# A change to a kernel

A Trainium2 kernel in Tile for eight cores. Each change is traced through the code before it is run; then its result is given, and at the end why.

## The reference

~~~python
import numpy as np
import jax
import jax.numpy as jnp
def _softmax(x, axis=-1):
    return jax.nn.softmax(x, axis=axis)
def _gelu(x):
    return jax.nn.gelu(x, approximate=True)
def _silu(x):
    return jax.nn.silu(x)
def _sigmoid(x):
    return jax.nn.sigmoid(x)
def _layernorm(x, axis=-1, eps=1e-05):
    m = jnp.mean(x, axis=axis, keepdims=True)
    v = jnp.var(x, axis=axis, keepdims=True)
    return (x - m) / jnp.sqrt(v + eps)
def _scatter_add(tgt, idx, src, axis=0):
    return tgt.at[idx].add(src)
def _segment_sum(src, seg, n):
    return jax.ops.segment_sum(src, seg, n)
kernel_name = 'mk_adaln_d1_jaxref_r8_ee359a'
def setup_float32(seed: int=0):
    np.random.seed(seed)
    _w = jnp.asarray
    def _L0_attn_setup():
        import jax, jax.numpy as jnp
        import numpy as np
        HIDDEN = 512
        NHQ = 32
        NHKV = 8
        HEAD_DIM = HIDDEN // NHQ
        THETA = 10000.0
        def _rope(x, theta_base):
            b, h, s, d = x.shape
            inv_freq = 1.0 / theta_base ** (jnp.arange(0, d, 2, dtype=jnp.float32)[:d // 2] / d)
            freqs = jnp.arange(s, dtype=jnp.float32)[:, None] * inv_freq[None, :]
            cos = jnp.cos(freqs).astype(x.dtype)
            sin = jnp.sin(freqs).astype(x.dtype)
            x1, x2 = (x[..., :d // 2], x[..., d // 2:])
            return jnp.concatenate([x1 * cos - x2 * sin, x2 * cos + x1 * sin], axis=-1)
        key = jax.random.key(0)
        ks = jax.random.split(key, 5)
        std = 1.0 / np.sqrt(HIDDEN)
        x = jax.random.normal(ks[0], (2, 256, HIDDEN), dtype=jnp.float32)
        Wq = jax.random.normal(ks[1], (HIDDEN, HIDDEN), dtype=jnp.float32) * std
        Wk = jax.random.normal(ks[2], (HIDDEN, NHKV * HEAD_DIM), dtype=jnp.float32) * std
        Wv = jax.random.normal(ks[3], (HIDDEN, NHKV * HEAD_DIM), dtype=jnp.float32) * std
        Wo = jax.random.normal(ks[4], (HIDDEN, HIDDEN), dtype=jnp.float32) * std
        return {'x': x, 'Wq': Wq, 'Wk': Wk, 'Wv': Wv, 'Wo': Wo}
    _L0_attn_in = _L0_attn_setup()
    def _L0_ffn_setup():
        import jax, jax.numpy as jnp
        import numpy as np
        M = 512
        K = 512
        def _make_2to4_mask(key, shape):
            scores = jax.random.normal(key, shape)
            g = scores.reshape(shape[0], shape[1] // 4, 4)
            rank = jnp.argsort(jnp.argsort(-jnp.abs(g), axis=-1), axis=-1)
            return (rank < 2).reshape(shape).astype(jnp.float32)
        key = jax.random.key(0)
        k_x, k_w12, k_b12, k_w3, k_b3, k_m = jax.random.split(key, 6)
        x = jax.random.normal(k_x, (4, 256, K), dtype=jnp.float32)
        w12_dense = jax.random.normal(k_w12, (2 * M, K), dtype=jnp.float32) * (1.0 / np.sqrt(K))
        mask12 = _make_2to4_mask(k_m, (2 * M, K))
        w12 = w12_dense * mask12
        b12 = jax.random.normal(k_b12, (2 * M,), dtype=jnp.float32) * 0.01
        w3 = jax.random.normal(k_w3, (M, M), dtype=jnp.float32) * (1.0 / np.sqrt(M))
        b3 = jax.random.normal(k_b3, (M,), dtype=jnp.float32) * 0.01
        return {'x': x, 'w12': w12, 'b12': b12, 'w3': w3, 'b3': b3}
    _L0_ffn_in = _L0_ffn_setup()
    _L0_c = _w((lambda *s: np.random.randn(*s).astype(np.float32) * 0.05)(4, 512))
    _L0_wmod = _w((lambda *s: np.random.randn(*s).astype(np.float32) * 0.05)(512, 6 * 512) * 512 ** (-0.5))
    _d = {'L0_attn_x': _L0_attn_in['x'], 'L0_attn_Wq': _L0_attn_in['Wq'], 'L0_attn_Wk': _L0_attn_in['Wk'], 'L0_attn_Wv': _L0_attn_in['Wv'], 'L0_attn_Wo': _L0_attn_in['Wo'], 'L0_ffn_w12': _L0_ffn_in['w12'], 'L0_ffn_b12': _L0_ffn_in['b12'], 'L0_ffn_w3': _L0_ffn_in['w3'], 'L0_ffn_b3': _L0_ffn_in['b3'], 'L0_c': _L0_c, 'L0_wmod': _L0_wmod}
    _x0 = _d['L0_attn_x']
    _d['L0_attn_x'] = jax.random.normal(jax.random.fold_in(jax.random.key(0), 1), (4, 256, 512), dtype=_x0.dtype)
    del _x0
    return _d
def reference_float32(L0_attn_x, L0_attn_Wq, L0_attn_Wk, L0_attn_Wv, L0_attn_Wo, L0_ffn_w12, L0_ffn_b12, L0_ffn_w3, L0_ffn_b3, L0_c, L0_wmod):
    def _L0_attn_ref(x, Wq, Wk, Wv, Wo):
        import jax, jax.numpy as jnp
        import numpy as np
        HIDDEN = 512
        NHQ = 32
        NHKV = 8
        HEAD_DIM = HIDDEN // NHQ
        THETA = 10000.0
        def _rope(x, theta_base):
            b, h, s, d = x.shape
            inv_freq = 1.0 / theta_base ** (jnp.arange(0, d, 2, dtype=jnp.float32)[:d // 2] / d)
            freqs = jnp.arange(s, dtype=jnp.float32)[:, None] * inv_freq[None, :]
            cos = jnp.cos(freqs).astype(x.dtype)
            sin = jnp.sin(freqs).astype(x.dtype)
            x1, x2 = (x[..., :d // 2], x[..., d // 2:])
            return jnp.concatenate([x1 * cos - x2 * sin, x2 * cos + x1 * sin], axis=-1)
        b, s, _ = x.shape
        q_per_kv = NHQ // NHKV
        q = (x @ Wq).reshape(b, s, NHQ, HEAD_DIM).transpose(0, 2, 1, 3)
        k = (x @ Wk).reshape(b, s, NHKV, HEAD_DIM).transpose(0, 2, 1, 3)
        v = (x @ Wv).reshape(b, s, NHKV, HEAD_DIM).transpose(0, 2, 1, 3)
        q = _rope(q, THETA)
        k = _rope(k, THETA)
        qg = q.reshape(b, NHKV, q_per_kv, s, HEAD_DIM)
        scores = jnp.einsum('bkgqd,bkmd->bkgqm', qg, k) / np.sqrt(HEAD_DIM)
        causal = jnp.tril(jnp.ones((s, s), dtype=bool))
        scores = jnp.where(causal, scores, -jnp.inf)
        attn = jax.nn.softmax(scores, axis=-1)
        out = jnp.einsum('bkgqm,bkmd->bkgqd', attn, v)
        out = out.reshape(b, NHQ, s, HEAD_DIM).transpose(0, 2, 1, 3).reshape(b, s, HIDDEN)
        return out @ Wo
    def _L0_ffn_ref(x, w12, b12, w3, b3):
        import jax, jax.numpy as jnp
        import numpy as np
        M = 512
        K = 512
        def _make_2to4_mask(key, shape):
            scores = jax.random.normal(key, shape)
            g = scores.reshape(shape[0], shape[1] // 4, 4)
            rank = jnp.argsort(jnp.argsort(-jnp.abs(g), axis=-1), axis=-1)
            return (rank < 2).reshape(shape).astype(jnp.float32)
        x12 = jnp.einsum('bsk,mk->bsm', x, w12) + b12
        x1, x2 = jnp.split(x12, 2, axis=-1)
        x4 = jax.nn.silu(x1) * x2
        return jnp.einsum('bsm,nm->bsn', x4, w3) + b3
    x = L0_attn_x
    mod = (_silu(L0_c) @ L0_wmod).reshape(L0_c.shape[0], 6, 1, -1)
    sa, ca, ga, sb, cb, gb = (mod[:, 0], mod[:, 1], mod[:, 2], mod[:, 3], mod[:, 4], mod[:, 5])
    ga = (2 * (ga >= 0) - 1) * jnp.maximum(jnp.abs(ga), 0.25)
    gb = (2 * (gb >= 0) - 1) * jnp.maximum(jnp.abs(gb), 0.25)
    h = _layernorm(x, axis=-1) * (1 + ca) + sa
    x = x + ga * _L0_attn_ref(h, L0_attn_Wq, L0_attn_Wk, L0_attn_Wv, L0_attn_Wo)
    h = _layernorm(x, axis=-1) * (1 + cb) + sb
    x = x + gb * _L0_ffn_ref(h, L0_ffn_w12, L0_ffn_b12, L0_ffn_w3, L0_ffn_b3)
    return x
_drawn_inputs = setup_float32
def setup_float32(seed=0):
    import zlib
    import numpy as np
    out = dict(_drawn_inputs(seed))
    spreads = {}
    factors = {'L0_ffn_b12': 31.453, 'L0_ffn_b3': 23.24}
    for name, (base, spread) in spreads.items():
        noise = np.random.default_rng([zlib.crc32(name.encode()), seed]).standard_normal(out[name].shape)
        drawn = base * np.exp(spread * noise) if base else spread * noise
        out[name] = jnp.asarray(drawn.astype(out[name].dtype))
    for name, factor in factors.items():
        out[name] = (out[name] * factor).astype(out[name].dtype)
    return out
def setup_inputs():
    return {k: jnp.asarray(v).astype(jnp.bfloat16) for k, v in setup_float32(0).items()}
def reference(**inputs):
    out = reference_float32(**{k: v.astype(jnp.float32) for k, v in inputs.items()})
    return jax.tree.map(lambda v: v.astype(jnp.bfloat16), out)
~~~

## The kernel

This version passes the check below.

~~~python
import numpy as np
import ml_dtypes
import concourse.bass as bass
from concourse import mybir
from concourse.libnrt import (
    TRN2_NUM_CORES_PER_NODE,
    PhysicalAddress,
    get_dma_mask_from_physical,
    logical_to_physical_core_id,
)
A = mybir.ActivationFunctionType
O = mybir.AluOpType
BF = mybir.dt.bfloat16
F32 = mybir.dt.float32
CORES = ("core_a", "core_b", "hbm")
GROUPS = [list(range(8))]
def input_shard_spec():
    return {
        "L0_attn_x": (("core_a", "core_b"), None, None),
        "L0_ffn_w12": (CORES, None),
        "L0_ffn_w3": (CORES, None),
        "L0_wmod": (None, CORES),
    }
def _consts():
    inv = 1.0 / 10000.0 ** (np.arange(0, 16, 2) / 16.0)
    rot = np.zeros((128, 128), np.float32)
    for j in range(4):
        b = 32 * j
        for r in range(8):
            for a, c in ((r, r), (r + 24, r), (r + 8, r + 8), (r + 16, r + 8),
                         (r + 8, r + 16), (r + 16, r + 16), (r, r + 24), (r + 24, r + 24)):
                rot[b + a, b + c] = 1.0
    perm = np.zeros((2, 128, 256), np.float32)
    rest = np.zeros((2, 128, 256 + 128 + 128), np.float32)
    for h in range(2):
        order = [np.arange(64) + 64 * blk for blk in (h, 1 - h, 3 - h, 2 + h)]
        t0 = np.concatenate(order[:2])
        t1 = np.concatenate(order[2:])
        tok = np.concatenate([t0, t1])
        ang = tok[None, :] * inv[:, None]
        cos, sin = np.cos(ang), np.sin(ang)
        rest[h, :, 0:256] = np.tile(np.concatenate([cos, cos, sin, -sin], 0), (4, 1))
        for k, t in enumerate((t0, t1)):
            perm[h, t - 128 * k, 128 * k + np.arange(128)] = 1.0
            rest[h, :, 256 + 64 * k:320 + 64 * k] = t[:, None] <= t[None, :64]
        rest[h, :, 384:512] = rot
    return perm.astype(ml_dtypes.bfloat16), rest.astype(ml_dtypes.bfloat16)
def kernel(tc, ins, outs):
    E = mybir.EngineType
    with (
        tc.sbuf_pool(name="sb", bufs=1) as sb,
        tc.psum_pool(name="ps", bufs=1) as ps,
        tc.manual_schedule(engines={E.PE, E.Activation, E.DVE, E.Pool, E.SP}),
    ):
        _body(tc, ins, outs, sb, ps)
def _body(tc, ins, outs, sb, ps):
    nc = tc.nc
    E = mybir.EngineType
    pe, dve, act, pool, sp = nc.tensor, nc.vector, nc.scalar, nc.gpsimd, nc.sync
    ins = {k: v[tuple(slice(None) for _ in v.shape)] for k, v in ins.items()}
    x, out = ins["L0_attn_x"], outs[0][:, :, :]
    cperm, crest = _consts()
    cperm = nc.inline_tensor(cperm, name="adaln_perm")
    crest = nc.inline_tensor(crest, name="adaln_rest")
    def T(name, shape, dt=BF, **kw):
        return sb.tile(shape, dt, name=name, **kw)
    def S(name, dt=F32):
        return ps.tile([128, 2, 512 if dt is F32 else 1024], dt, tag="S", bufs=2, name=name)
    def OB(name, shape, dt=F32):
        return ps.tile(list(shape), dt, tag="o", bufs=2, name=name)
    def TB(name, shape, dt=F32):
        return ps.tile(list(shape), dt, tag="t", bufs=2, name=name)
    ones = T("ones", [128, 512])
    onef = T("onef", [128, 1], F32)
    eps = T("eps", [128, 1], F32)
    vz = T("vz", [128, 2, 8, 48])
    oz = T("oz", [128, 48])
    every = T("every", [128, 7, 512])
    ident = T("ident", [128, 128])
    sel = T("sel", [8, 8, 128])
    c16 = T("c16", [16, 128])
    wm = T("wm", [128, 4, 384])
    xt = [T(f"x{k}", [128, 512]) for k in range(2)]
    pmt = T("pmt", [128, 256])
    cst = T("cst", [128, 512])
    wk = T("wk", [128, 4, 128])
    wv = T("wv", [128, 4, 128])
    wq = [T(f"wq{s}", [128, 4, 256]) for s in range(2)]
    wo = T("wo", [128, 4, 512])
    w12s = T("w12s", [128, 512])
    w3s = T("w3s", [64, 512])
    b12 = T("b12", [1, 1024])
    b3 = T("b3", [1, 512])
    kp = "(c p) f -> p c f"
    wmd = ins["L0_wmod"].rearrange(kp, p=128)
    wqd = ins["L0_attn_Wq"].rearrange(kp, p=128)
    sp.dma_start(out=xt[0][:], in_=x[0, 0:128, :])
    sp.dma_start(out=xt[1][:], in_=x[0, 128:256, :])
    pool.dma_start(out=c16[:], in_=ins["L0_c"].rearrange("b (c p) -> (b c) p", p=128))
    sp.dma_start(out=wm[:, 0:2], in_=wmd[:, 0:2])
    sp.dma_start(out=wm[:, 2:4], in_=wmd[:, 2:4])
    pid = sp.partition_id()
    h01 = pid % 2
    sp.dma_start(out=pmt[:], in_=cperm[bass.ds(h01, 1), :, :].rearrange("o p f -> (o p) f"))
    sp.dma_start(out=wq[0][:], in_=wqd[:, :, 0:256])
    act.preload_act_table(A.Silu)
    rope = cst[:, 0:256]
    mask = [cst[:, 256:320], cst[:, 320:384]]
    rotP = cst[:, 384:512]
    perm = [pmt[:, 0:128], pmt[:, 128:256]]
    dve.memset(ones[:].bitcast(mybir.dt.int32), 0x3F803F80)
    dve.memset(vz[:].bitcast(F32), 0.0)
    dve.memset(oz[:].bitcast(F32), 0.0)
    dve.memset(oz[:, 16:32], 1.0)
    pool.affine_select(out=ident[:], in_=ones[:, 0:128], pattern=[[-1, 128]], compare_op=O.is_equal,
                       fill=0.0, base=0, channel_multiplier=1)
    pool.dma_start(out=wk[:], in_=ins["L0_attn_Wk"].rearrange(kp, p=128))
    pool.memset(eps[:], 1e-5)
    pool.memset(onef[:], 1.0)
    b3g = T("b3g", [128, 512])
    row0 = T("row0", [128, 128])
    pool.memset(b3g[:].bitcast(F32), 0.0)
    pool.memset(row0[:].bitcast(F32), 0.0)
    pool.memset(row0[0:1, :], 1.0)
    pool.memset(every[:].bitcast(F32), 0.0)
    dve.tensor_copy(sel[:], ident[0:8, 0:8].unsqueeze(2).to_broadcast([8, 8, 128]))
    early = S("early")
    def warm(n, cols=512):
        for _ in range(n):
            pe.matmul(early[:, 0, 0:cols], ones[:, 0:128], ones[:, 0:cols], start=True, stop=True)
    warm(5)
    sc16 = T("sc16", [16, 128])
    sct = T("sct", [128, 4, 4])
    act.activation(sc16[:], c16[:], A.Silu)
    act.preload_act_table_set("natural_log_exp_and_others")
    warm(1)
    pct = TB("pct", (128, 16), BF)
    pe.transpose(pct[:], sc16[:], ident[0:16, 0:16])
    mv = [T(f"mv{k}", [128, 2], F32) for k in range(3)]
    rs = [T(f"rs{k}", [128, 1], F32) for k in range(3)]
    rs01 = T("rs01", [128, 2], F32)
    hn = [[T(f"hn{k}{b}", [128, 256]) for b in range(2)] for k in range(2)]
    xc = [T(f"xc{k}", [128, 256], F32) for k in range(2)]
    def stats(k, srcs):
        st = T(f"st{k}", [128, len(srcs), 6], F32)
        for i, src in enumerate(srcs):
            dve.bn_stats(st[:, i, :], src)
        dve.bn_aggr(mv[k][:], st[:].rearrange("p n s -> p (n s)"))
    st = T("st", [128, 2, 6], F32)
    mv01 = T("mv01", [128, 2, 2], F32)
    dve.bn_stats(st[:, 0, :], xt[0][:])
    dve.bn_stats(st[:, 1, :], xt[1][:])
    dve.bn_aggr(mv01[:, 0, :], st[:, 0, :])
    dve.tensor_copy(sct[:], pct[:].rearrange("p (b c) -> p c b", b=4))
    dve.bn_aggr(mv01[:, 1, :], st[:, 1, :])
    def center(k):
        dve.tensor_scalar(xc[k][:], xt[k][:, 256:512], mv01[:, k, 0:1], None, op0=O.subtract)
    center(0)
    warm(1)
    warm(1, 128)
    pm = TB("pm", (128, 3, 4))
    def pm_mm(k):
        for j in range(3):
            pe.matmul(pm[:, j, :], wm[:, k, 128 * j:128 * (j + 1)], sct[:, k, :], start=k == 0 and j == 0, stop=k == 3,
                      skip_group_check=True)
    pm_mm(0)
    pm_mm(1)
    pm_mm(2)
    pm_mm(3)
    warm(1)
    warm(1, 256)
    wk2 = T("wk2", [128, 4, 8, 2, 16])
    wk5 = wk[:].rearrange("p c (g d) -> p c g d", g=8)
    msend = T("msend", [128, 8, 3], F32)
    dve.tensor_copy(msend[:].rearrange("p (b h) j -> p b h j", h=2),
                    pm[:].rearrange("p j b -> p b j").unsqueeze(2).to_broadcast([128, 4, 2, 3]))
    center(1)
    dve.tensor_copy(cst[0:1, 0:1], msend[0:1, 0, 0:1])
    act.activation(rs01[:], mv01[:, :, 1], A.Ln, bias=eps[:, 0:1])
    act.activation(rs01[:], rs01[:], A.Exp, scale=-0.5)
    for k in range(2):
        dve.tensor_scalar(hn[k][0][:], xt[k][:, 0:256], mv01[:, k, 0:1], rs01[:, k:k + 1], op0=O.subtract, op1=O.mult)
    act.activation(hn[0][1][:], xc[0][:], A.Copy, scale=rs01[:, 0:1])
    act.activation(hn[1][1][:], xc[1][:], A.Copy, scale=rs01[:, 1:2])
    sp.dma_start(out=cst[:], in_=crest[bass.ds(h01, 1), :, :].rearrange("o p f -> (o p) f"))
    sp.dma_start(out=wq[1][:], in_=wqd[:, :, 256:512])
    sp.dma_start(out=wv[:], in_=ins["L0_attn_Wv"].rearrange(kp, p=128))
    sp.dma_start(out=w12s[:], in_=ins["L0_ffn_w12"])
    sp.dma_start(out=w3s[:], in_=ins["L0_ffn_w3"])
    wod = ins["L0_attn_Wo"].rearrange("(s a i d) f -> s i a d f", s=2, a=8, i=2, d=16)
    for s in range(2):
        for i in range(2):
            sp.dma_start(out=wo[:, 2 * s + i, :], in_=wod[s, i])
    sp.dma_start(out=b12[:], in_=ins["L0_ffn_b12"].unsqueeze(0))
    sp.dma_start(out=b3[:], in_=ins["L0_ffn_b3"].unsqueeze(0))
    modr = T("modr", [128, 8, 3], F32)
    with tc.collective(replica_groups=GROUPS, shared_outs=[modr[:]], sems=1) as cc:
        (recv,) = cc.sems
        inc = cc.remote_dma_broadcast_einops(modr[:], msend[:], remote_sem=recv, rearrange="R p S f -> S p R f")
        pool.tensor_copy(wk2[:], wk5.unsqueeze(3).to_broadcast([128, 4, 8, 2, 16]))
        cc.wait_inc(recv, inc, acquire=[modr[:]])
    mod = modr[:].rearrange("p r j -> p (r j)")
    sa, ca, ga, sb_, cb, gb = (mod[:, 4 * i:4 * i + 4] for i in range(6))
    wq2 = T("wq2", [128, 4, 2, 4, 4, 2, 16])
    wq6 = [w[:].rearrange("p c (j i d) -> p c i j d", j=4, i=4) for w in wq]
    wkd = wk2[:].rearrange("p c (s j) a d -> p c s (j a d)", s=2)
    wqd_ = wq2[:].rearrange("p c s i j a d -> p c s i (j a d)")
    def dupq(eng, c, s):
        eng.tensor_copy(wq2[:, c, s], wq6[s][:, c].unsqueeze(3).to_broadcast([128, 4, 4, 2, 16]))
    forder = (0, 2, 1, 3)
    phf = [None] * 4
    for f in forder:
        phf[f] = (OB if f % 2 == 0 else TB)("phT", (128, 256), BF)[:]
    for f in (0, 1, 2, 3):
        for k in range(2):
            pe.transpose(phf[f][:, 128 * k:128 * (k + 1)], hn[k][f // 2][:, 128 * (f % 2):128 * (f % 2) + 128],
                         perm[k])
    warm(1, 256)
    ca1 = T("ca1", [128, 4], F32)
    hT = T("hT", [128, 4, 256])
    dve.tensor_scalar(ca1[:], ca, 1.0, None, op0=O.add)
    cb1 = T("cb1", [128, 4], F32)
    sg = T("sg", [128, 2, 4], F32)
    ab = T("ab", [128, 2, 4], F32)
    gc = T("gc", [128, 8])
    gT = T("gT", [8, 128])
    gbc = []
    gab = mod.rearrange("p (k f) -> p k f", f=4)[:, 2:6:3, :]
    def mod_h(eng, f, t=slice(0, 256)):
        if eng is act:
            act.activation(hT[:, f, t], phf[f][:, t], A.Identity, scale=ca1[:, f:f + 1], bias=sa[:, f:f + 1])
        else:
            dve.tensor_scalar(hT[:, f, t], phf[f][:, t], ca1[:, f:f + 1], sa[:, f:f + 1], op0=O.mult, op1=O.add)
    def gate_rows(n, where):
        pg = where("pg", (128, 512))
        for f in range(4):
            pe.matmul(pg[:, 128 * f:128 * (f + 1)], sel[:, 4 * n + f, :], gT[:], start=True, stop=True)
        g = T(f"gbc{n}", [128, 512])
        gbc.append(g)
        return lambda eng: (eng.copy if eng is act else eng.tensor_copy)(g[:], pg[:])
    mod_h(dve, 0)
    mod_h(act, 2)
    mod_h(dve, 1)
    mod_h(dve, 3)
    dupq(pool, 1, 0)
    dupq(dve, 0, 0)
    act.copy(wq2[:, 2, 0], wq6[0][:, 2].unsqueeze(3).to_broadcast([128, 4, 4, 2, 16]))
    dupq(pool, 3, 0)
    pool.tensor_scalar(cb1[:], cb, 1.0, None, op0=O.add)
    kcs = T("kcs", [128, 2, 256])
    krT = T("krT", [128, 2, 256])
    qT = [T(f"qT{s}", [128, 4, 128]) for s in range(2)]
    qown = hT[:].rearrange("p c (k t) -> p c k t", k=2)[:, :, :, 0:64]
    rq = rope.rearrange("p (k t) -> p k t", k=2)[:, :, 0:64].unsqueeze(1).to_broadcast([128, 2, 2, 64])
    pk = [None, None]
    pq = [[None, None], [None, None]]
    zorder = (0, 1, 2, 3)
    def k_mm(s):
        pk[s] = OB("pk", (128, 256))
        for n, c in enumerate(forder):
            pe.matmul(pk[s][:], wkd[:, c, s], hT[:, c, :], start=n == 0, stop=n == 3)
    def k_rope(s):
        dve.tensor_tensor(kcs[:, s, :], pk[s][:], rope, op=O.mult)
    def k_rot(s):
        pr = OB("pr", (128, 256))
        pe.matmul(pr[:], rotP, kcs[:, s, :], start=True, stop=True)
        if s:
            dve.tensor_copy(krT[:, s, :], pr[:])
        else:
            act.copy(krT[:, s, :], pr[:])
    def q_mm(s, b, ap, parts=(0, 1)):
        for i in parts:
            for n, c in enumerate(forder):
                pe.matmul(ap[:, 128 * i:128 * i + 128].rearrange("p (k t) -> p k t", k=2), wqd_[:, c, s, 2 * b + i],
                          qown[:, c], start=n == 0, stop=n == 3)
        pq[s][b] = ap
    def q_rope(s, b):
        dve.tensor_tensor(qT[s][:, 2 * b:2 * b + 2, :].rearrange("p i (k t) -> p i k t", k=2),
                          pq[s][b].rearrange("p (i k t) -> p i k t", i=2, k=2), rq, op=O.mult)
    k_mm(0)
    k_rope(0)
    pqa = S("pqa")
    q_mm(0, 0, pqa[:, 0, 0:256])
    q_rope(0, 0)
    q_mm(0, 1, early[:, 1, 0:256], (0,))
    k_rot(0)
    q_mm(0, 1, early[:, 1, 0:256], (1,))
    dve.tensor_scalar(sg[:], gab, 0.0, 0.5, op0=O.is_ge, op1=O.subtract)
    q_rope(0, 1)
    dve.tensor_tensor(ab[:], gab, sg[:], op=O.mult)
    dupq(dve, 2, 1)
    dve.scalar_tensor_tensor(gc[:].rearrange("p (k f) -> p k f", k=2), ab[:], 0.125, sg[:], op0=O.max, op1=O.mult)
    k_mm(1)
    dupq(dve, 3, 1)
    k_rope(1)
    et = {}
    oT = T("oT", [128, 2, 256])
    lnl = T("lnl", [128, 2, 256], F32)
    def scores0(u):
        s, j0 = divmod(2 * u, 4)
        t0 = S("t0")
        for d in range(2):
            j = j0 + d
            r = slice(32 * j, 32 * j + 32)
            pe.matmul(t0[:, d, :], krT[r, s, 0:128], qT[s][r], start=True, stop=True, tile_position=(32 * j, 0))
        e0 = T("e0", [128, 8, 128], bufs=4)
        act.activation(e0[:].rearrange("p (d i) t -> p d (i t)", d=2), t0[:], A.Exp, scale=0.25)
        et[u] = [e0]
    def scores1(u):
        s, j0 = divmod(2 * u, 4)
        t1 = [TB("t1", (128, 256)) for _ in range(2)]
        for d in range(2):
            j = j0 + d
            r = slice(32 * j, 32 * j + 32)
            pe.matmul(t1[d][:], krT[r, s, 128:256], qT[s][r, :, 64:128], start=True, stop=True,
                      tile_position=(32 * j, 0))
        e1 = T("e1", [128, 8, 64], bufs=4)
        for d in range(2):
            act.activation(e1[:, 4 * d:4 * d + 4, :].rearrange("p i t -> p (i t)"), t1[d][:], A.Exp, scale=0.25)
        et[u].append(e1)
    def mask0(u, eng=dve):
        e0 = et[u][0]
        eng.tensor_tensor(e0[:, :, 0:64], e0[:, :, 0:64], mask[0].unsqueeze(1).to_broadcast([128, 8, 64]), op=O.mult)
    def mask1(u, eng=dve, d=slice(0, 8)):
        e1 = et[u][1][:, d, :]
        eng.tensor_tensor(e1, e1, mask[1].unsqueeze(1).to_broadcast([128, d.stop - d.start, 64]), op=O.mult)
    def pvs(s, kts=(0, 1), ws=(0, 1), hhs=(0, 1)):
        for kt in kts:
            for w in ws:
                for hh in hhs:
                    z = slice(16 - 16 * hh, 48 - 16 * hh)
                    for j in range(4):
                        ek = et[2 * s + j // 2][kt]
                        o = oL[s][w][32 * j:32 * j + 32, :].rearrange("p (i q) -> p i q", i=2)
                        i0 = 4 * (j % 2) + 2 * hh
                        lhsT = oz[:, z] if w else vz[:, kt, 4 * s + j, z]
                        pe.matmul(o[:, :, 64:128] if kt else o, lhsT, ek[:, i0:i0 + 2, :],
                                  start=kt == 0 and hh == 0 and (s == 1 or w == 0), stop=kt == 1 and hh == 1,
                                  tile_position=(0, 32 * j), skip_group_check=True)
    def log_sum(s):
        act.activation(lnl[:, s, :], oL[s][1], A.Ln)
    def norm(s):
        rl = T("rl", [128, 256], F32, bufs=2)
        for i in range(2):
            c = slice(128 * i, 128 * i + 128)
            act.activation(rl[:, c], lnl[:, s, c], A.Exp, scale=-1.0)
            dve.tensor_tensor(oT[:, s, c], oL[s][0][:, c], rl[:, c], op=O.mult)
    def check_sq(s):
        pool.tensor_tensor(sq[:, s, :], lnl[:, s, :], lnl[:, s, :], op=O.mult)
    def check_exp(s):
        act.activation(sq[:, s, :], sq[:, s, :], A.Exp, scale=0.022, accum_out=okc[:, s:s + 1])
    wog = T("wog", [128, 4, 512])
    w3g = T("w3g", [128, 4, 512])
    bcol = T("bcol", [128, 8], F32)
    for c in range(2):
        dupq(pool, c, 1)
    scores0(0)
    scores1(0)
    scores0(1)
    pgt = OB("pgt", (8, 128), BF)
    pe.transpose(pgt[:], gc[:], ident[:])
    dve.tensor_scalar(gT[:], pgt[:], 4.0, None, op0=O.mult)
    gdram = nc.dram_tensor("gate_row", (512,), BF)[:]
    sp.dma_start(out=gdram.rearrange("(f p) -> f p", f=4), in_=gT[4:8, :])
    gbc1 = (T("gbc1", [128, 512]))
    sp.dma_start(out=gbc1[:], in_=gdram.unsqueeze(0).to_broadcast([128, 512]))
    pq1 = [OB("pq1", (128, 256)), None]
    q_mm(1, 0, pq1[0][:])
    q_rope(1, 0)
    k_rot(1)
    mask0(0, pool)
    pq1[1] = S("pq1")
    q_mm(1, 1, pq1[1][:, 0, 0:256])
    q_rope(1, 1)
    scores1(1)
    mask1(0, pool)
    gate_rows(0, OB)(dve)
    scores0(2)
    pv = OB("pv", (128, 2, 128))
    for k in range(2):
        for c in range(4):
            pe.matmul(pv[:, k, :], hT[:, c, 128 * k:128 * (k + 1)], wv[:, c, :], start=c == 0, stop=c == 3)
    scores1(2)
    scores0(3)
    mask0(1)
    mask1(1)
    dve.tensor_copy(vz[:, :, :, 16:32], pv[:].rearrange("p k (g d) -> p k g d", g=8))
    mask0(2)
    pw = OB("pw", (128, 768), BF)
    for c in range(4):
        pe.transpose(pw[:, 128 * c:128 * (c + 1)], w12s[:, 128 * c:128 * (c + 1)], ident[:])
    for c in range(4):
        pe.transpose(pw[:, 512 + 64 * c:512 + 64 * (c + 1)], w3s[:, 128 * c:128 * (c + 1)], ident[0:64, 0:64])
    for c in range(2):
        pool.tensor_tensor(wog[:, c, :], wo[:, c, :], gbc[0][:], op=O.mult)
    wsend = T("wsend", [128, 768])
    dve.tensor_copy(wsend[:], pw[:])
    wall = T("wall", [128, 8, 768])
    gather = tc.collective(replica_groups=GROUPS, shared_outs=[wall[:]], sems=1)
    gcc = gather.__enter__()
    wsent = gcc.remote_dma_broadcast_einops(wall[:], wsend[:], remote_sem=gcc.sems[0], repeat="R p f -> S p R f")
    w12T = wall[:, :, 0:512].rearrange("p r (c m) -> p r c m", c=4)
    w3T = wall[:, :, 512:768].rearrange("p r (c n) -> p r c n", c=4)
    for c in range(2, 3):
        pool.tensor_tensor(wog[:, c, :], wo[:, c, :], gbc[0][:], op=O.mult)
    def w3_gate(eng, c):
        eng.tensor_tensor(w3g[:, c, :].rearrange("p (r n) -> p r n", r=8), w3T[:, :, c, :],
                          gbc1[:].rearrange("p (r n) -> p r n", r=8), op=O.mult)
    oLt = [OB("oL", (128, 2, 256)) for _ in range(2)]
    oL = [[oLt[0][:, 0, :], oLt[0][:, 1, :]], [oLt[1][:, 0, :], S("l1")[:, 0, 0:256]]]
    mask1(2)
    scores1(3)
    pvs(0)
    px = [TB("px", (128, 256)) for _ in range(2)]
    def x_mm(px):
        for b in range(2):
            pe.matmul(px[b][0:64, :], perm[0][:, 0:64], xt[0][:, 256 * b:256 * (b + 1)], start=True, stop=False,
                      skip_group_check=True)
            pe.matmul(px[b][64:128, :], perm[1][:, 0:64], xt[1][:, 256 * b:256 * (b + 1)], start=True, stop=False,
                      skip_group_check=True)
    def wo_mm(px, c, stop=False, bs=(0, 1)):
        for b in bs:
            pe.matmul(px[b][:], oT[:, c // 2, 128 * (c % 2):128 * (c % 2) + 128], wog[:, c, 256 * b:256 * (b + 1)],
                      start=False, stop=stop, skip_group_check=True)
    okc = T("okc", [128, 2], F32)
    bad = T("bad", [1, 1], mybir.dt.int32)
    sq = T("sq", [128, 2, 256], F32)
    pc = []
    def check_sum():
        pc.append(OB("pc", (1, 1)))
        for s in range(2):
            pe.matmul(pc[0][:], okc[:, s:s + 1], onef[:], start=s == 0, stop=s == 1)
    def check_flag():
        dve.tensor_scalar(bad[:], pc[0][:], 3.7e32, 0.0, op0=O.is_le, op1=O.is_equal)
        return nc.values_load(bad[0:1, 0:1], engines=[E.PE, E.Activation, E.DVE], min_val=0, max_val=1)
    mask0(3)
    for d in range(2):
        mask1(3, d=slice(4 * d, 4 * d + 4))
    dve.tensor_tensor(wog[:, 3, :], wo[:, 3, :], gbc[0][:], op=O.mult)
    pvs(1, (0,), (1,))
    pvs(1, (0,), (0,), (0,))
    log_sum(0)
    pvs(1, (1,), (1,))
    pvs(1, (0,), (0,), (1,))
    norm(0)
    dve.tensor_tensor(b3g[0:1, :], b3[:], gbc1[0:1, :], op=O.mult)
    check_sq(0)
    log_sum(1)
    pvs(1, (1,), (0,))
    x_mm(px)
    wo_mm(px, 0)
    wo_mm(px, 1)
    norm(1)
    check_exp(0)
    check_sq(1)
    check_exp(1)
    for b in range(2):
        wo_mm(px, 2, bs=(b,))
        wo_mm(px, 3, True, bs=(b,))
    gcc.wait_inc(gcc.sems[0], wsent, acquire=[wall[:]])
    gather.__exit__(None, None, None)
    for c in range(3):
        w3_gate(pool, c)
    def safe_attention():
        pmx = TB("pmx", (128, 128), BF)
        nm = T("nm", [128, 256], F32)
        pe.transpose(pmx[:], cst[:, 256:384], ident[:])
        dve.memset(nm[0:64, 128:256], -1e30)
        dve.memset(nm[64:128, 0:128], 0.0)
        dve.tensor_scalar(nm[0:64, 0:128], pmx[0:64, :], 1.0, 1e30, op0=O.subtract, op1=O.mult)
        dve.tensor_scalar(nm[64:128, 128:256], pmx[64:128, :], 1.0, 1e30, op0=O.subtract, op1=O.mult)
        on = T("on", [128, 2, 2, 4, 2, 16])
        for h in range(32):
            s, j, hh, ii = h // 16, h // 4 % 4, h // 2 % 2, h % 2
            r = slice(32 * j, 32 * j + 32)
            p = S("psafe")
            pe.matmul(p[:, 0, 0:256], qT[s][r, h % 4, :], krT[r, s, :], start=True, stop=True,
                      tile_position=(32 * j, 0))
            sm = T("sm", [128, 256], F32, bufs=2)
            mx = T("mx", [128, 1], F32, bufs=2)
            ls = T("ls", [128, 1], F32, bufs=2)
            es = T("es", [128, 256], bufs=2)
            eT = T("eT", [128, 2, 128], bufs=2)
            dve.tensor_tensor(sm[:], p[:, 0, 0:256], nm[:], op=O.add)
            dve.reduce_max(mx[:], sm[:], axis=mybir.AxisListType.X)
            dve.tensor_scalar(mx[:], mx[:], -0.25, None, op0=O.mult)
            act.activation(es[:], sm[:], A.Exp, scale=0.25, bias=mx[:, 0:1], accum_out=ls[:])
            pT = TB("pT", (128, 2, 128), BF)
            for kt in range(2):
                pe.transpose(pT[:, kt, :], es[:, 128 * kt:128 * kt + 128], ident[:])
            dve.tensor_copy(eT[:], pT[:])
            po = OB("po", (128, 16))
            for kt in range(2):
                pe.matmul(po[:], eT[:, kt, :], vz[:, kt, 4 * s + j, 16:32], start=kt == 0, stop=kt == 1)
            dve.reciprocal(ls[:], ls[:])
            dve.tensor_scalar(on[:, s, ii, j, hh, :], po[:], ls[:, 0:1], None, op0=O.mult)
        for s in range(2):
            for ii in range(2):
                pT = TB("pT", (128, 2, 128), BF)
                pe.transpose(pT[:, 0, :], on[:, s, ii].rearrange("p j h d -> p (j h d)"), ident[:])
                dve.tensor_copy(oT[:, s, 128 * ii:128 * ii + 128], pT[:, 0, :])
    res = T("res", [128, 512])
    def rest(px, guarded):
        pz0 = S("pz")
        pza = S("pz")
        def warm2(n, cols=512):
            for _ in range(n):
                pe.matmul(pz0[:, 0, 0:cols], ones[:, 0:128], ones[:, 0:cols], start=True, stop=True)
        warm2(1)
        flag = None
        if guarded:
            check_sum()
            pb = OB("pb", (128, 16), BF)
            for r in range(8):
                pe.transpose(pb[:, 2 * r:2 * r + 1], b12[0:1, 128 * r:128 * (r + 1)], ident[0:1, 0:1])
        warm2(4)
        h2 = T("h2", [128, 512])
        stats(2, [px[b][:] for b in range(2)])
        act.activation(rs[2][:], mv[2][:, 1:2], A.Ln, bias=eps[:, 0:1])
        act.activation(rs[2][:], rs[2][:], A.Exp, scale=-0.5)
        h2T = T("h2T", [128, 4, 128])
        if guarded:
            flag = check_flag()
            dve.tensor_copy(bcol[:], pb[:, 0:16:2])
        act.preload_act_table(A.Silu)
        for b in range(2):
            dve.tensor_scalar(h2[:, 256 * b:256 * b + 256], px[b][:], mv[2][:, 0:1], rs[2][:, 0:1], op0=O.subtract,
                              op1=O.mult)
        ph2 = OB("ph2", (128, 2, 128), BF)
        pf2 = [ph2[:, 0, :], ph2[:, 1, :], OB("ph2", (128, 128), BF)[:], pza[:, 0, 0:64].bitcast(BF)]
        def z_mm(u, i, cs=range(4)):
            for c in cs:
                pe.matmul(pz[u][i], w12T[:, u + 4 * i, c, :], h2T[:, c, :], start=c == 0, stop=c == 3,
                          skip_group_check=True)
        for b in range(2):
            for f in (2 * b, 2 * b + 1):
                pe.transpose(pf2[f], h2[:, 128 * f:128 * (f + 1)], ident[:])
            pe.matmul(px[b][:], row0[:], b3g[:, 256 * b:256 * b + 256], start=False, stop=False,
                      skip_group_check=True)
        for f in zorder:
            if f == 3:
                act.activation(h2T[:, f, :], pf2[f], A.Identity, scale=cb1[:, f:f + 1], bias=sb_[:, f:f + 1])
            else:
                dve.tensor_scalar(h2T[:, f, :], pf2[f], cb1[:, f:f + 1], sb_[:, f:f + 1], op0=O.mult, op1=O.add)
        if guarded:
            w3_gate(dve, 3)
        x4T = T("x4T", [128, 4, 128])
        sil = [T(f"sil{u}", [128, 128], F32) for u in range(4)]
        def silu(u):
            act.activation(sil[u][:], pz[u][0], A.Silu, bias=bcol[:, u:u + 1])
        def x4(u):
            dve.scalar_tensor_tensor(x4T[:, u, :], pz[u][1], bcol[:, u + 4:u + 5], sil[u][:], op0=O.add, op1=O.mult)
        def w3_mm(u, b):
            pe.matmul(px[b][:], x4T[:, u, :], w3g[:, u, 256 * b:256 * b + 256], start=False, stop=u == 3,
                      skip_group_check=True)
        pz = [[pz0[:, i, 0:128] for i in range(2)], [OB("pz", (128, 128))[:] for _ in range(2)]]
        for c in range(2):
            z_mm(0, 0, (c,))
            z_mm(0, 1, (c,))
        z_mm(1, 0, (0, 1))
        for c in range(2, 4):
            z_mm(0, 0, (c,))
            z_mm(0, 1, (c,))
        silu(0)
        x4(0)
        z_mm(1, 0, (2, 3))
        silu(1)
        z_mm(1, 1)
        x4(1)
        pz += [[pza[:, 0, 0:128], OB("pz", (128, 128))[:]], [pza[:, 1, 0:128], OB("pz", (128, 128))[:]]]
        z_mm(2, 0)
        z_mm(3, 0)
        silu(2)
        silu(3)
        z_mm(2, 1)
        x4(2)
        z_mm(3, 1)
        x4(3)
        for u, b in ((0, 0), (1, 0), (0, 1), (2, 0), (1, 1), (3, 0), (2, 1), (3, 1)):
            w3_mm(u, b)
        dve.tensor_copy(res[:, 0:256], px[0][:])
        act.copy(res[:, 256:512], px[1][:])
        return flag
    flag = rest(px, True)
    with tc.If(flag > 0):
        safe_attention()
        px = [TB("px", (128, 256)) for _ in range(2)]
        x_mm(px)
        for c in range(4):
            wo_mm(px, c, c == 3)
        rest(px, False)
    pieces = [slice(0, 32), slice(32, 64), slice(64, 96), slice(96, 128)]
    with tc.collective(replica_groups=GROUPS, shared_outs=[every[:]], sems=len(pieces)) as cc:
        recv = cc.sems
        for arm in tc.SwitchCoreId([E.Pool], n=2 * TRN2_NUM_CORES_PER_NODE):
            rank = arm.logical % 8
            root = logical_to_physical_core_id(arm.logical - rank, arm.node_id_4, trn_type="TRN2")
            if rank:
                pa = PhysicalAddress.from_phys(root)
                mask_e = get_dma_mask_from_physical(arm.pa.phys, root)
                for n, p in enumerate(pieces):
                    cc.remote_dma(every[p, rank - 1, :], res[p, :], remote_sem=recv[n], pid=pa.pnc,
                                  routing_id=pa.rid, dma_engine_mask=mask_e)
            else:
                cc.wait_entry_barrier(synchronizes=[])
                total = 0
                for r in range(1, 8):
                    src = logical_to_physical_core_id(arm.logical + r, arm.node_id_4, trn_type="TRN2")
                    total += bin(get_dma_mask_from_physical(src, root)).count("1")
                for n, p in enumerate(pieces):
                    cc.wait_inc(recv[n], total, acquire=[every[p]])
    sp.dma_start(out=out[0, 0:64, :], in_=res[0:64, :])
    sp.dma_start(out=out[0, 192:256, :], in_=res[64:128, :])
    def store(eng, odd, n):
        p = pieces[n]
        row = p.start + (64 if odd else (128 if p.start >= 64 else 0))
        eng.dma_start(out=out[0 if odd else 1:4, row:row + p.stop - p.start, :].rearrange("b p f -> p b f"),
                      in_=every[p, 0 if odd else 1:7:2, :])
    store(act, True, 0)
    store(pool, False, 0)
    store(sp, True, 1)
    store(pool, False, 1)
    store(act, True, 2)
    store(pool, False, 2)
    store(sp, True, 3)
    store(act, False, 3)
~~~

## The check

Each version is built for the chip and then run in the instruction-level simulator with its race detector on. The run must end, and the outputs must be finite and agree with the reference within bounds. A version can fail by a data race, a semaphore race, a deadlock, NaN or inf, wrong values, a read of memory that it has not written, or a refusal by the build. The simulator fills memory that was never written with NaN and refuses most reads of bytes that still belong to an earlier tile. Tile gives a tile its slot at its first write; tiles of one tag take their slots in the order in which the code first writes them, while other ready work may be reordered; a deadlock over slots is found when the kernel is built.

## Change 1, to the kernel above

~~~diff
--- before.py
+++ after.py
@@ -553,21 +553,15 @@
         def w3_mm(u, b):
             pe.matmul(px[b][:], x4T[:, u, :], w3g[:, u, 256 * b:256 * b + 256], start=False, stop=u == 3,
                       skip_group_check=True)
-        pz = [[pz0[:, i, 0:128] for i in range(2)], [OB("pz", (128, 128))[:] for _ in range(2)]]
-        for c in range(2):
-            z_mm(0, 0, (c,))
-            z_mm(0, 1, (c,))
-        z_mm(1, 0, (0, 1))
-        for c in range(2, 4):
-            z_mm(0, 0, (c,))
-            z_mm(0, 1, (c,))
-        silu(0)
-        x4(0)
-        z_mm(1, 0, (2, 3))
-        silu(1)
-        z_mm(1, 1)
-        x4(1)
+        pz = [[pz0[:, i, 128 * u:128 * u + 128] for i in range(2)] for u in range(2)]
         pz += [[pza[:, 0, 0:128], OB("pz", (128, 128))[:]], [pza[:, 1, 0:128], OB("pz", (128, 128))[:]]]
+        for c in range(4):
+            for u in range(2):
+                for i in range(2):
+                    z_mm(u, i, (c,))
+        for u in range(2):
+            silu(u)
+            x4(u)
         z_mm(2, 0)
         z_mm(3, 0)
         silu(2)
~~~

### Trace

1. The diff has three parts, all inside `rest`.
   - The `pz` rows for u = 0 and 1 change. Before, u = 0 used `pz0[:, i, 0:128]` and u = 1 used two `OB("pz", (128, 128))` tiles of tag "o". After, both use `pz0[:, i, 128 * u:128 * u + 128]`.
   - The `pz += ...` line for u = 2 and 3 is unchanged in text, but now comes before the first `z_mm`.
   - The explicit sequence of `z_mm`, `silu`, `x4` for u = 0, 1 becomes a nest with c outermost, then u, then i. It is followed by `silu(u)`, `x4(u)` for both u.

2. Layout of the new tiles. `pz0 = S("pz")` is `[128, 2, 512]` in fp32, so `pz0[:, 0, :]` is one 2 KiB bank and `pz0[:, 1, :]` is the next. Columns by group:
   - (u=0, i=0): first bank, bytes 0 to 511 per partition.
   - (u=1, i=0): first bank, bytes 512 to 1023.
   - (u=0, i=1): second bank, bytes 0 to 511.
   - (u=1, i=1): second bank, bytes 512 to 1023.
   The byte ranges are disjoint and in bounds. Each matmul output of 128 fp32 columns stays in one bank.

3. Tag "o" has two slots. The order of first writes in a guarded `rest` is now `pc`, `pb`, two `ph2`, then `pz[2][1]` and `pz[3][1]`; two allocations are gone. Could the remaining two wait for ever? Their slots are those of the two `ph2` tiles. The last readers of those are the `h2T` operations for f = 0, 1, 2 on DVE, which precede every `z_mm` by data. `z_mm(2, 1)` writes the first and `z_mm(3, 1)` the second, in creation order. No cycle forms. Moving `pz +=` earlier has no effect by itself, because a slot is given at the first write, not at the call.

4. Is `pza` disturbed? `pf2[3]` is `pza[:, 0, 0:64].bitcast(BF)`, read by `act.activation(h2T[:, f, :], pf2[f], ...)` for f = 3. `pz[2][0]` overwrites it in `z_mm(2, 0)`, which needs `h2T[:, 0..3]` and still follows the new nest on PE. That order stands.

5. Can two engines meet in one PSUM bank? All 16 matmuls of the nest are issued before `silu(0)`. Afterwards ACT reads `pz[0][0]` and `pz[1][0]`, both in the first bank; DVE reads `pz[0][1]` and `pz[1][1]`, both in the second. While `x4(0)` reads the second bank on DVE, `silu(1)` reads the first on ACT. These are separate banks of one tensor, and Tile orders same-bank pairs inside a tensor. `z_mm(2, 0)` and `z_mm(3, 0)` go to `pza`. No collision appears.

6. Earlier writers of `pz0`: `warm2` runs `pe.matmul(pz0[:, 0, 0:cols], ..., start=True, stop=True)` over all 512 columns of the first bank, setting all its bits. Could those sums leak into z? The first matmul of each group carries `start=c == 0`, so they do not. The second bank likewise begins with a starting matmul.

7. Next is the accumulation itself. `z_mm` issues `pe.matmul(pz[u][i], w12T[:, u + 4 * i, c, :], h2T[:, c, :], start=c == 0, stop=c == 3, skip_group_check=True)`. Do two groups now stand open in one bank and quadrant? The output covers 128 partitions, hence all four quadrants. The Trainium skill's page on PSUM says a starting matmul clears the written-bits of the whole 2 KiB bank over the quadrants it writes, without touching data. It adds that a later non-starting matmul overwrites where the bit is clear.

8. First trip, c = 0, in issue order. PE runs under `manual_schedule`, and matmuls complete in program order.
   - u=0, i=0: start. Bits of the first bank are cleared; columns 0:128 get product P(0,0,c0) and their bits are set.
   - u=0, i=1: the same in the second bank.
   - u=1, i=0: start. Bits of the whole first bank are cleared, columns 0:128 included. Columns 128:256 get their product and bits. Columns 0:128 still hold P(0,0,c0), but with clear bits.
   - u=1, i=1: the same in the second bank.

9. Second trip, c = 1.
   - u=0, i=0: start is False and the bits of columns 0:128 are clear, so P(0,0,c1) overwrites P(0,0,c0) and sets the bits. The c = 0 term is lost.
   - u=0, i=1: the c = 0 term is lost in the second bank too.
   - u=1, i=0 and i=1: bits are set, so both add correctly.

10. Middle and last trips, c = 2 and 3. No starting matmul remains, so all four groups add. Final sums: u = 1 holds c0+c1+c2+c3; u = 0 holds c1+c2+c3 only, in both i = 0 and i = 1.

11. Does something stop this earlier? `skip_group_check=True` on the call turns off the group check, and operand shapes are as before. The overwritten elements are finite, so no NaN follows. The memory was written by this tile before it is read. The nest's PE-to-PE writes, all from one row tile, are ordered. So the fault shows only as numbers.

12. How large is it? `silu(0)` and `x4(0)` use the short sums, so features 0 to 127 of x1 and x2 lack 128 of their 512 contraction terms. With h of about unit spread and half of w12 masked out, z has spread near 0.7, and the missing part about 0.35 in both factors. A quarter of the `x4T` features are then off by roughly 0.2. Through `w3g`, with w3 spread 1/sqrt(512) and a gate of magnitude at least 0.25, that puts an error of about 0.025 on outputs of order 1, spread over every token and column. That is several times bf16 rounding. The exact bounds of the check are not printed.

13. Weighing: slots, banks between engines, bounds and operand legality close. The lost c = 0 term is certain on every schedule, in the main path and not only in the guarded fallback. The forecast is finite but wrong outputs. The remaining doubt is only whether the bounds are loose enough to let an error of this size through.

Verdict before the run: it gives wrong values (chance of passing: 5 in 100).

### Result

The version gave wrong values.

~~~text
AssertionError: relative error 3.459602e-02 > 2e-2
assert 0.034596021379321634 < 0.02
~~~

## Trying a fix

Steps 8 to 10 found the fault: u=1's start clears u=0's written-bits. The message's relative error, 3.459602e-02 against the bound 2e-2, fits u=0's missing c=0 term. Only u=0 may start each shared bank; u=2 and u=3 keep their starts.

~~~diff
--- before.py
+++ after.py
@@ -531,5 +531,5 @@
         def z_mm(u, i, cs=range(4)):
             for c in cs:
-                pe.matmul(pz[u][i], w12T[:, u + 4 * i, c, :], h2T[:, c, :], start=c == 0, stop=c == 3,
+                pe.matmul(pz[u][i], w12T[:, u + 4 * i, c, :], h2T[:, c, :], start=c == 0 and u != 1, stop=c == 3,
                           skip_group_check=True)
         for b in range(2):
~~~

In each bank of pz0, u=0 at c=0 clears all bits and sets only its own columns. The first u=1 matmul then finds clear bits and overwrites, even over the sums of warm2, and later trips add all terms. PE order puts u=0 first in both calls of rest. Slots and instruction order stay as in the version that ran to its end, so a hidden second fault is the small remaining risk. Chance of passing: 95 in 100.

The patched version passed the check.

The run confirms the forecast: with u=0 as the only one of the two z groups in each bank of `pz0` that starts, the outputs agree within the bounds. The patched version was not run on a chip. The patch cures the fault. It adds no order and gives up nothing of the change: the shared banks and the nest with `c` outermost stay. No other printed place needs mending, since `z_mm(2, 0)` and `z_mm(3, 0)` write different banks of `pza`.

## Why change 1 failed

The rule is the Trainium skill's, on its PSUM page: two groups that are open together in one bank and quadrant cannot both start. The patch uses one of the ways that the page allows: only the matmul issued first there starts, and the groups use disjoint columns. Before the change, u=0 used two banks of `pz0` and u=1 its own "o" tiles, so no two open groups shared a bank.

On a chip the failing version would lose the same terms: that page reports this overwrite as measured, with no error raised.

The trace in hindsight. Steps 7 to 10 decided it, and recounted they hold: of the 16 matmuls, those of u=0 leave three of four terms and those of u=1 leave four.

Step 3 is false in "which precede every `z_mm` by data": the c=0 matmuls need only `h2T[:, 0, :]`, so only f=0 precedes them by data. Its conclusion survives, because `z_mm(2, 1)` follows the whole nest on PE.

Step 12 recounted: sqrt(128/512) times 0.2 times 0.25 is 0.025, an estimate of the right order beside the reported error. The result settles the doubt about loose bounds. The pass of the patched version, which differs only in the start condition, bears out that the slots and banks of steps 3 to 5 hid no second fault that the check can see.

To carry over. When matmul groups are packed into one PSUM bank and their loops are interleaved, list the starts per bank and quadrant: a second start while another group there is unfinished drops that group's earlier terms. Check this by hand wherever `skip_group_check=True` stands.
